# A change to a kernel

A Trainium2 kernel in raw Bass. Each change is traced through the code before it is run; then its result is given, and at the end why.

## The inputs

The reference program's inputs, by name, type and shape:

~~~text
x: float32 [1354, 512]
adj: float32 [1354, 1354]
L0_gnn_weight: float32 [512, 512]
L0_gnn_bias: float32 [512]
L0_ffn_norm_w: float32 [512]
L0_ffn_w_macro: float32 [4, 512]
L0_ffn_w_micro: float32 [4, 2, 512]
L0_ffn_w1: float32 [8, 1024, 512]
L0_ffn_w2: float32 [8, 512, 1024]
~~~

## The kernel

This version passes the check below. Parts that the changes do not touch are left out, as marked.

~~~python
from contextlib import ExitStack
import concourse.bass as bass
from concourse import mybir
from concourse.alu_op_type import AluOpType as ALU
ACT = mybir.ActivationFunctionType
AX = mybir.AxisListType
F32 = mybir.dt.float32
F32R = mybir.dt.float32r
BF16 = mybir.dt.bfloat16
I32 = mybir.dt.int32
U32 = mybir.dt.uint32
P = 128
# ... lines 13 to 15 left out
LOOPS = 2
HALF = 512
def adj_ffn_program(nc, x, adj_t, gnn_w, gnn_b, norm_w, w_route, w1, w2, out):
    N, D = out.shape
    n_tiles = x.shape[0] // P
    last_rows = N - (n_tiles - 1) * P
    E, _, _, F = w1.shape
    G = w_route.shape[2] - E
    PICK = E // G
    KD = D // P
    KF = F // P
    HALVES = F // HALF
    CHUNKS = 2 * KD
    CW = F
    REGION = (n_tiles + 1) * P
    ROW = D + 1 + E
    GT = 4
# ... lines 33 to 40 stand in the diff
            return ctx.enter_context(nc.sbuf_tensor(name, shape, dt))
        def psum(name, shape):
            return ctx.enter_context(nc.psum_tensor(name, shape, F32))
        def sem(name):
            return ctx.enter_context(nc.semaphore(name))
        def dram(name, shape):
# ... lines 47 to 53 stand in the diff
        odd_area = weights[:, 1, :, :].rearrange("p a b -> p (a b)")
        sup = [even_area[:, h * n_tiles * D:(h + 1) * n_tiles * D] for h in range(2)]
        gw0 = 2 * n_tiles * D
        gw = [even_area[:, gw0 + h * KD * D:gw0 + (h + 1) * KD * D] for h in range(2)]
        adj = [[odd_area[:, (2 * b + h) * ADJ:(2 * b + h + 1) * ADJ] for h in range(2)] for b in range(2)]
        adj_raw = [raw[:, b * ADJ:(b + 1) * ADJ] for b in range(2)]
        XR = 4
# ... lines 61 to 66 stand in the diff
        zn = sb("zn", [P, 2, GT, ROW], F32)
        hidden = sb("hidden", [P, F], F32)
        xin = sb("xin", [P, ROW], F32)
        xT = [sb(f"xT_{h}", [P, KD * P], F32R) for h in ("hi", "lo")]
        hT = [sb(f"hT_{h}", [P, KF * P], F32R) for h in ("hi", "lo")]
        y_out = sb("y_out", [P, D], F32)
        y_row = sb("y_row", [P, 1], U32)
        zT = [y_out, sb("zT", [P, KD * P], F32)]
        w_norm = sb("w_norm", [P, D], F32)
        bias = xin[:, 0:D]
        ident = sb("ident", [P, P], F32)
        before = sb("before", [P, P], BF16)
        ones = sb("ones", [P, P], BF16)
        wr = sb("wr", [P, KD, G + E], F32)
        tok = sb("tok", [P, n_tiles + 1], F32)
# ... lines 82 to 86 left out
        eps_rms = sb("eps_rms", [P, 1], F32)
# ... lines 88 to 91 left out
        sumsq = sb("sumsq", [P, LOOPS * n_tiles], F32)
        rms = sb("rms", [P, LOOPS * n_tiles], F32)
        rrms = sb("rrms", [P, LOOPS * n_tiles], F32)
        lg = sb("lg", [P, GT, G + E], F32)
        gt_ = sb("gt", [P, GT, G, G], F32)
        eq_ = sb("eq", [P, GT, G, G], F32)
# ... lines 98 to 105 left out
        esum = sb("esum", [P, GT], F32)
        num = sb("num", [P, GT, G], F32)
        den = sb("den", [P, GT], F32)
        lv = sb("lv", [P, GT, G], F32)
# ... lines 110 to 116 stand in the diff
        n_f = sb("n_f", [1, E], F32)
# ... lines 118 to 122 left out
        pad_table = [sb(f"pad_table{L}", [1, E], I32) for L in range(LOOPS)]
# ... lines 124 to 126 left out
        ht_ps = psum("ht_ps", [P, 2, HALF])
# ... lines 128 to 150 stand in the diff
        s_step = sem("vector_steps")
# ... lines 152 to 163 left out
        s_adjl = sem("adj_lo_made")
# ... lines 165 to 170 stand in the diff
        s_znT = sem("zn_turned")
        s_zT = sem("zT_copied")
        s_lg = sem("logits_made")
        s_lgt = sem("logits_taken")
# ... lines 175 to 178 left out
        s_slot = sem("slots_made")
        s_table = sem("tables_made")
        s_padt = sem("pad_tile_made")
        s_wh = sem("weight_hi_made")
        s_wl = sem("weight_lo_made")
# ... lines 184 to 194 left out
        s_y = sem("y_summed")
# ... lines 196 to 202 stand in the diff
        def w2_part(par, h, kf):
            c0 = KD * CW + kf * D
            return weights[:, par, h, c0:c0 + D]
# ... lines 206 to 209 left out
        def table_value(eng, L, e):
            cell = tile_table[L][0:1, e:e + 1] if isinstance(e, int) else tile_table[L][0:1, bass.ds(e, 1)]
            least = (e if isinstance(e, int) else 1) + E * L
            return eng.value_load(cell, min_val=least, max_val=4 * n_tiles * LOOPS)
        def experts(eng, L, tile):
# ... lines 215 to 227 left out
            start = table_value(eng, L, E - 3)
# ... lines 229 to 244 stand in the diff
        @block.sync
        def _(sp):
            def load_x(i):
                if i >= XR:
                    sp.wait_ge(s_xn, i - XR + 1)
                sp.dma_start(x_raw[i % XR], x[i * P:(i + 1) * P, :]).then_inc(s_x[i % XR], 16)
# ... lines 251 to 254 left out
            def load_residual(i):
                b = i % 2
# ... lines 257 to 264 stand in the diff
                if i == 0:
                    sp.dma_start(gw_raw.rearrange("p (k n) -> p k n", k=KD),
# ... lines 267 to 269 left out
            sp.dma_start(bias, gnn_b.partition_broadcast(P)).then_inc(s_const, 16)
            sp.dma_start(w_norm[:], norm_w.partition_broadcast(P)).then_inc(s_const, 16)
            sp.dma_start(wr[:], w_route.rearrange("k p n -> p k n")).then_inc(s_const, 16)
            for i in range(XR, n_tiles):
                load_x(i)
            load_residual(0)
            load_residual(1)
# ... lines 277 to 335 stand in the diff
            pool.iota(tok_i, [[P, n_tiles + 1]], base=0, channel_multiplier=1)
# ... lines 337 to 364 stand in the diff
            def split_hi(dst, src, ready):
                act.copy(dst, src).then_inc(ready, 1)
            def std_of(i):
                act.wait_ge(s_var, i + 1)
                act.activation(std[:, i:i + 1], mv[:, i, 1:2], ACT.Sqrt, bias=eps_ln[:, 0:1]).then_inc(s_std, 1)
            def adj_hi(i):
                act.wait_ge(s_adj[i % 2], 16 * (i // 2 + 1))
# ... lines 372 to 383 stand in the diff
                    act.wait_ge(s_lg, n - 1)
                act.copy(zT[n % 2][:], turn_ps[n % 2][:]).then_inc(s_zT, 1)
            def exps(Q, nt):
                act.wait_ge(s_exi, Q + 1)
                act.activation(ex[:, 0:nt, :], ex_in[:, 0:nt, :], ACT.Exp).then_inc(s_exo, 1)
            def load_chunk(en, c):
                w, k = (w1, c) if c < KD else (w2, c - KD)
                src = w[en, k] if isinstance(en, int) else w[bass.ds(en, 1), k, :, :].rearrange("a p n -> p (a n)")
                act.dma_start(raw_chunk(c), src).then_inc(s_raw[c], 16)
# ... lines 393 to 403 stand in the diff
                    if j >= 2:
                        act.wait_ge(s_sup, j - 1)
                    split_hi(hT[0][:, j % 2 * D:(j % 2 + 1) * D], turn_ps[j % 2][:], s_xnh)
# ... lines 407 to 430 stand in the diff
                act.wait_ge(s_raw[c], 16)
                split_hi(chunk(0, 0, c), raw_chunk(c), s_wh)
                act.wait_ge(s_wl, c + 1)
# ... lines 434 to 451 stand in the diff
                    split_hi(xT[0][:], xt_ps[:], s_xh)
                def tile(g, e, par, first, prev, start):
                    more = first and not (L == LOOPS - 1 and isinstance(e, int) and e == E - 1)
                    load = first and not (L == LOOPS - 1 and isinstance(e, int) and e >= E - 2)
                    en = e + E * L
                    def next_hi(c):
                        act.wait_ge(s_raw[c], 16 * (en + 2) if isinstance(en, int) else en * 16 + 32)
# ... lines 459 to 467 left out
                    for half in range(HALVES):
                        act.wait_ge(s_h, g * HALVES + (half + 1))
# ... lines 470 to 476 left out
                    if load:
                        for c in range(KD):
                            act.wait_ge(s_wl, en * CHUNKS + (CHUNKS + c + 1))
                            load_chunk((e + 2) % E if isinstance(e, int) else e + 2, c)
                    for half in range(HALVES):
                        act.wait_ge(s_ht, g * HALVES + (half + 1))
                        split_hi(hT[0][:, half * HALF:(half + 1) * HALF], ht_ps[:, half, :], s_hh)
                    if more:
# ... lines 485 to 493 stand in the diff
        def _(pe):
            def turn(dst, src, kd0, n, ready):
                for k in range(n):
                    m = pe.transpose(dst[:, k * P:(k + 1) * P], src[:, (kd0 + k) * P:(kd0 + k + 1) * P], ident[:])
                m.then_inc(ready, 1)
            def product(dst, pairs, ready):
                for k, ((ah, al), (bh, bl)) in enumerate(pairs):
                    pe.matmul(dst, ah, bh, start=(k == 0), stop=False)
# ... lines 502 to 519 stand in the diff
                pe.wait_ge(s_mask, Q + 1)
                pe.matmul(rk_ps[:, 0:(nt + 1) * E], before[:], mask[:, 0:nt + 1, :].rearrange("p t e -> p (t e)"),
                          start=True, stop=True)
                for t in range(nt):
# ... lines 524 to 528 left out
            for i in range(n_tiles + 1):
# ... lines 530 to 534 left out
                if i >= 1:
# ... lines 536 to 541 left out
                    c0 = j % 2 * D
# ... lines 543 to 546 left out
            for i in range(n_tiles + 4):
                if i < n_tiles:
                    pe.wait_ge(s_adjl, i + 1)
                    if i >= 2:
                        pe.wait_ge(s_x1, i - 1)
                    product(h_ps[:, i % 2, :],
                            [([adj[i % 2][h][:, j * P:(j + 1) * P] for h in range(2)],
                              [sup[h][:, j * D:(j + 1) * D] for h in range(2)]) for j in range(n_tiles)], s_conv)
# ... lines 555 to 574 stand in the diff
                    pe.wait_ge(s_xin, g * 16 + 16 * (L + 1))
                    turn(xt_ps, xin, 0, KD, s_xt)
                def y_product(nxt, par, chunks):
                    pe.wait_ge(s_wl, chunks)
                    pe.wait_ge(s_yt, nxt)
                    for half in range(HALVES):
                        pe.wait_ge(s_hl, nxt * HALVES + (half + 1))
# ... lines 582 to 587 left out
                def tile(g, e, par, first, prev, start):
                    en = e + E * L
                    if first:
                        pe.wait_ge(s_wl, en * CHUNKS + KD)
# ... lines 592 to 599 left out
                    for half in range(HALVES):
                        pe.wait_ge(s_silu, g * HALVES + (half + 1))
                        turn(ht_ps[:, half, :], hidden, half * KD, KD, s_ht)
                turn_x(table_value(pe, L, 0))
                ended = experts(pe, L, tile)
                y_product(ended, (E - 1) % 2, E * (L + 1) * CHUNKS)
        @block.vector
        def _(dve):
            steps = [0]
            def step(ins):
                steps[0] += 1
                ins.then_inc(s_step, 1)
                dve.wait_ge(s_step, steps[0])
            def lo(dst, src, hi, ready):
                dve.tensor_tensor(dst, src, hi.bitcast(F32), ALU.subtract).then_inc(ready, 1)
            def moments(i, src):
                step(dve.bn_stats(stats[:, i, :], src))
                dve.bn_aggr(mv[:, i, :], stats[:, i, :]).then_inc(s_var, 1)
            def normalise(i, dst, src, ready):
                dve.wait_ge(s_std, i + 1)
                step(dve.reciprocal(rstd[:, i:i + 1], std[:, i:i + 1]))
                dve.tensor_scalar(dst, src, mv[:, i, 0:1], rstd[:, i:i + 1], ALU.subtract,
                                  ALU.mult).then_inc(ready, 1)
# ... lines 623 to 642 stand in the diff
                u = lg[:, t_, G:].rearrange("p t (g k) -> p t g k", k=PICK)
                step(dve.tensor_reduce(top[:, t_], macro, AX.X, ALU.max))
                step(dve.tensor_tensor(d1[:, t_, :], u[:, :, :, 0], u[:, :, :, 1], ALU.subtract))
# ... lines 646 to 657 stand in the diff
                step(dve.tensor_tensor(flat_g(gt_), flat_g(gt_), flat_g(eq_), ALU.add))
                step(dve.tensor_reduce(rank[:, t_, :], gt_[:, t_, :, :], AX.X, ALU.add))
                dve.tensor_tensor(pick[:, t_, :, 0], u[:, :, :, 0], u[:, :, :, 1], ALU.is_ge)
                step(dve.tensor_tensor(pick[:, t_, :, 1], u[:, :, :, 0], u[:, :, :, 1], ALU.is_lt))
                for s in range(2):
                    ins = dve.scalar_tensor_tensor(
                        out=chosen[s][:, t_, :].rearrange("p t (g k) -> p (t g) k", k=PICK),
                        in0=bc(rank[:, t_, :].rearrange("p t g -> p (t g)").unsqueeze(2), [P, nt * G, PICK]),
                        scalar=float(s), in1=pick[:, t_, :, :].rearrange("p t g k -> p (t g) k"),
                        op0=ALU.is_equal, op1=ALU.mult)
                step(ins)
                dve.memset(mask[:, nt, :], 0.0)
                full = nt - 1 if tiles[-1] == n_tiles - 1 else nt
                ins = dve.tensor_tensor(mask[:, 0:full, :], chosen[0][:, 0:full, :], chosen[1][:, 0:full, :], ALU.add)
                if full < nt:
                    step(dve.tensor_tensor(placed[0][:, full, :], chosen[0][:, full, :], chosen[1][:, full, :],
                                           ALU.add))
                    ins = dve.tensor_scalar(mask[:, full, :], placed[0][:, full, :], valid[:, 0:1], None, ALU.mult)
# ... lines 676 to 682 stand in the diff
                step(dve.scalar_tensor_tensor(out=num[:, t_, :], in0=rank[:, t_, :], scalar=2.0, in1=ex[:, t_, 0:G],
                                              op0=ALU.is_lt, op1=ALU.mult))
                step(dve.tensor_reduce(den[:, t_], num[:, t_, :], AX.X, ALU.add))
                step(dve.scalar_tensor_tensor(out=den[:, t_], in0=esum[:, t_], scalar=EPS, in1=den[:, t_],
                                              op0=ALU.mult, op1=ALU.add))
                step(dve.reciprocal(den[:, t_], den[:, t_]))
                step(dve.tensor_scalar(lv[:, t_, :], ex[:, t_, G:], EPS, 1.0 + EPS, ALU.mult, ALU.add))
                step(dve.reciprocal(lv[:, t_, :], lv[:, t_, :]))
                step(dve.tensor_tensor(num[:, t_, :], num[:, t_, :], bc(den[:, t_].unsqueeze(2), [P, nt, G]),
# ... lines 692 to 700 stand in the diff
                    ins = dve.tensor_tensor(placed[s][:, t_, :], place[:, t_, :], chosen[s][:, t_, :], ALU.mult)
                step(ins)
                for s in range(2):
# ... lines 704 to 710 stand in the diff
                step(dve.tensor_scalar(n_i[:], n_f[:], float(P - 1), None, ALU.add))
                step(dve.tensor_scalar(n_t[:], n_i[:], P.bit_length() - 1, None, ALU.logical_shift_right))
                step(dve.tensor_scalar(pre[0][:, 4:], n_t[:], 1.0, None, ALU.max))
                for k in range(3):
                    step(dve.tensor_tensor(pre[k + 1][:, 4:], pre[k][:, 4:], pre[k][:, 4 - 2 ** k:4 + E - 2 ** k],
                                           ALU.add))
                dve.tensor_copy(tile_table[L][:, 0:1], tiles_before[:])
# ... lines 718 to 725 stand in the diff
            for k in range(4):
# ... lines 727 to 739 left out
            dve.nop().then_inc(s_yt, 1)
# ... lines 741 to 749 stand in the diff
                if i < n_tiles:
# ... lines 751 to 753 left out
                if i >= 1:
# ... lines 755 to 757 left out
                    lo(hT[1][:, c], turn_ps[j % 2][:], hT[0][:, c], s_xnl)
                    if j >= 1:
# ... lines 760 to 795 stand in the diff
                lo(chunk(1, par, c), raw_chunk(c), chunk(0, par, c), s_wl)
# ... lines 797 to 816 stand in the diff
                        weight_lo(0, c, 0)
# ... lines 818 to 823 left out
                def take_y(nxt):
# ... lines 825 to 827 left out
                    dve.tensor_scalar(y_out[:], y_ps[:], meta_y[:, 1:2], None, ALU.mult).then_inc(s_yt, 1)
                def tile(g, e, par, first, prev, start):
# ... lines 830 to 847 left out
                    for half in range(HALVES):
                        c = slice(half * HALF, (half + 1) * HALF)
                        dve.wait_ge(s_hh, g * HALVES + (half + 1))
# ... lines 851 to 856 left out
                dve.wait_ge(s_meta, first_tile + (L + 1))
# ... lines 858 to 868 stand in the diff
    from concourse.bass_utils import run_bass_kernel_spmd
    x, adj, w1, w2 = (np.asarray(a) for a in (x, adj, L0_ffn_w1, L0_ffn_w2))
    N, D = x.shape
    E, F, _ = w1.shape
# ... lines 873 to 892 left out
~~~

## The check

Each version is built for the chip and then run in the instruction-level simulator with its race detector on. The run must end, and the outputs must be finite and agree with the reference within bounds. A version can fail by a data race, a semaphore race, a deadlock, NaN or inf, wrong values, a read of memory that it has not written, or a refusal by the build. The simulator fills memory that was never written with NaN and refuses most reads of bytes that still belong to an earlier tile. The race detector takes semaphore waits and drains, with what follows from them, as order. Queue order serves between TensorE's matmuls and transposes, except in the row-tile case below; on another engine it does not order a compute instruction's write after an earlier compute instruction's read, whatever the distance. It also counts as data races, when nothing orders them, two engines on one PSUM bank and 32-partition quadrant, reads included; two matmuls from different row tiles of one tiling mode into one bank and quadrant; and two Pool instructions in which different Q7 cores both read or both write the same 16 partitions, the cores being counted from each operand's start partition. A wait on an engine's compute instruction covers its earlier compute instructions. Most reads of SBUF or PSUM bytes last written under another tensor's name are refused, padding included.

## Change 1, to the kernel above

~~~diff
--- before.py
+++ after.py
@@ -33,8 +33,7 @@
     groups = [list(range(a, min(a + GT, n_tiles))) for a in range(0, n_tiles, GT)]
     NQ = len(groups)
     ADJ = n_tiles * P
-    FLAT = N * D // P
-    PIECE = FLAT // 4
+    assert NQ == 3 and len(groups[-1]) * ROW <= 2 * F
     N_LN = 2 * n_tiles
     with ExitStack() as ctx:
         def sb(name, shape, dt):
@@ -47,7 +46,7 @@
             return nc.dram_tensor(name, shape, F32, kind="Internal").ap()
         regions = dram("regions", (E * REGION, ROW))
         z_rows = dram("z_rows", (n_tiles * P + P, D))
-        x1_rows = dram("x1_rows", (n_tiles * P, D))
+        sum_rows = dram("sum_rows", (n_tiles * P + P, D))
         weights = sb("weights", [P, 2, 2, CHUNKS * CW], F32R)
         raw = sb("raw", [P, CHUNKS * CW], F32)
         even_area = weights[:, 0, :, :].rearrange("p a b -> p (a b)")
@@ -61,6 +60,9 @@
         x_raw = [raw[:, 2 * ADJ + b * D:2 * ADJ + (b + 1) * D] for b in range(XR)]
         gw_raw = raw[:, 2 * ADJ + XR * D:2 * ADJ + (XR + KD) * D]
         col0 = 2 * ADJ + (XR + KD) * D
+        z_buf = [raw[:, CHUNKS * CW - (2 - b) * D:CHUNKS * CW - (1 - b) * D] for b in range(2)]
+        LATE = CHUNKS - 2
+        raw_rows = raw[:, LATE * CW:]
         diff = raw[:, col0:col0 + P].bitcast(I32)
         tok_i = raw[:, col0 + P:col0 + P + n_tiles + 1].bitcast(I32)
         base_i = raw[:, col0 + 2 * P:col0 + 2 * P + E].bitcast(I32)
@@ -110,7 +112,7 @@
         place = sb("place", [P, GT, E], F32)
         placed = [sb(f"placed{s}", [P, GT, E], F32) for s in range(2)]
         slot_f = sb("slot_f", [P, 2, GT], F32)
-        slots = [sb(f"slots{b}", [P, 2, GT], U32) for b in range(2)]
+        slots = [sb(f"slots{q}", [P, 2, GT], U32) for q in range(NQ)]
         meta_next = sb("meta_next", [P, 1 + E], F32)
         meta_tile = sb("meta_tile", [P, 1 + E], F32)
         meta_y = sb("meta_y", [P, 2], F32)
@@ -128,23 +130,23 @@
         lg_ps = psum("lg_ps", [P, HALF])
         rk_ps = psum("rk_ps", [P, HALF])
         turn_ps = [xt_ps, y_ps]
+        logit_ps = [lg_ps, ht_ps[:, 1, :]]
         rk = rk_ps[:, 0:(GT + 1) * E].rearrange("p (t e) -> p t e", e=E)
         s_gw = sem("gw_loaded")
         s_const = sem("const_loaded")
         s_x = [sem(f"x_loaded{b}") for b in range(XR)]
         s_adj = [sem(f"adj_loaded{b}") for b in range(2)]
         s_res = [sem(f"residual_loaded{b}") for b in range(2)]
-        s_x1st = [sem(f"x1_stored{b}") for b in range(2)]
+        s_sumst = [sem(f"sum_stored{b}") for b in range(2)]
         s_zst = [sem(f"z_stored{b}") for b in range(2)]
-        s_zin = [sem(f"z_loaded{b}") for b in range(2 * GT)]
+        s_zin = [sem(f"z_loaded{i}") for i in range(n_tiles)]
         s_padz = sem("pad_rows_cleared")
         s_pad = sem("pads_filled")
-        s_disp = [sem(f"dispatched{b}") for b in range(2)]
+        s_disp = [sem(f"dispatched{q}") for q in range(NQ)]
         s_xin = sem("xin_loaded")
         s_raw = [sem(f"chunk_loaded{c}") for c in range(CHUNKS)]
-        s_added = sem("y_added")
-        s_fx = sem("x1_reloaded")
-        s_fz = [sem(f"z_reloaded{k}") for k in range(4)]
+        s_zadd = sem("y_added_to_z")
+        s_sumadd = sem("y_added_to_sum")
         s_out = sem("out_stored")
         s_iota = sem("iotas_made")
         s_made = sem("constants_made")
@@ -165,6 +167,7 @@
         s_conv = sem("convolution_summed")
         s_x1 = sem("x1_made")
         s_z = sem("z_made")
+        s_sum = sem("x1_plus_z_made")
         s_ss = sem("squares_summed")
         s_rms = sem("rms_made")
         s_zn = sem("zn_made")
@@ -196,7 +199,6 @@
         s_yt = sem("y_taken")
         s_begun = sem("y_adding")
         s_yf = sem("y_out_free")
-        s_final = sem("final_added")
         def w1_part(par, h, kd, half):
             c0 = kd * CW + half * HALF
             return weights[:, par, h, c0:c0 + HALF]
@@ -229,16 +231,12 @@
             for e in range(E - 3, E):
                 start = one(e, e % 2, start, True)
             return start
-        def dispatched(b, below):
-            return sum(2 * 16 * len(groups[q % NQ]) for q in range(below) if q % 2 == b)
-        def z_loads(Q, t):
-            return sum(q % 2 == Q % 2 and t < len(groups[q % NQ]) for q in range(NQ, Q + 1))
-        def flat(rows):
-            return rows.rearrange("r c -> (r c)").rearrange("(p f) -> p f", p=P)
-        def z_flat(k):
-            if k < 2:
-                return raw[:, FLAT + k * PIECE:FLAT + (k + 1) * PIECE]
-            return zn[:].rearrange("p a t c -> p (a t c)")[:, (k - 2) * PIECE:(k - 1) * PIECE]
+        def rows_buffer(L, q, t, c0=0, c1=ROW):
+            if q < 2 or L == 0:
+                return zn[:, q % 2, t, c0:c1]
+            return raw_rows[:, t * ROW + c0:t * ROW + c1]
+        def dispatched(q, L):
+            return 2 * 16 * len(groups[q]) * (L + 1)
         def rows_of(t):
             return last_rows if t == n_tiles - 1 else P
         block = ctx.enter_context(nc.Block())
@@ -257,8 +255,7 @@
                 if i < 2:
                     sp.wait_ge(s_xnT, n_tiles)
                 else:
-                    sp.wait_ge(s_x1st[b], 16 * (i // 2))
-                    sp.wait_ge(s_z, i - 1)
+                    sp.wait_ge(s_sumst[b], 16 * (i // 2))
                 sp.dma_start(hidden[:, b * D:(b + 1) * D], x[i * P:(i + 1) * P, :]).then_inc(s_res[b], 16)
             for i in range(XR):
                 load_x(i)
@@ -277,59 +274,59 @@
             for i in range(n_tiles):
                 if i + 2 < n_tiles:
                     load_adj(i + 2)
-                sp.wait_ge(s_x1, i + 1)
-                sp.dma_start(x1_rows[i * P:(i + 1) * P, :], hidden[:, i % 2 * D:(i % 2 + 1) * D]
-                             ).then_inc(s_x1st[i % 2], 16)
                 sp.wait_ge(s_z, i + 1)
-                sp.dma_start(z_rows[i * P:(i + 1) * P, :], zn[:, i // GT % 2, i % GT, 0:D]
-                             ).then_inc(s_zst[i % 2], 16)
+                sp.dma_start(z_rows[i * P:(i + 1) * P, :], z_buf[i % 2]).then_inc(s_zst[i % 2], 16)
+                sp.wait_ge(s_sum, i + 1)
+                sp.dma_start(sum_rows[i * P:(i + 1) * P, :], hidden[:, i % 2 * D:(i % 2 + 1) * D]
+                             ).then_inc(s_sumst[i % 2], 16)
                 if i + 2 < n_tiles:
                     load_residual(i + 2)
             for L in range(LOOPS):
                 if L > 0:
-                    sp.wait_ge(s_added, ended * 16)
+                    sp.wait_ge(s_zadd, ended * 16)
                     for q, tiles in enumerate(groups):
-                        Q = NQ * L + q
+                        if q == 2:
+                            sp.wait_ge(s_wl, (E * L + 1) * CHUNKS)
                         for t, i in enumerate(tiles):
-                            if t == 0:
-                                sp.wait_ge(s_disp[Q % 2], dispatched(Q % 2, Q))
-                            sp.dma_start(zn[:, Q % 2, t, 0:D], z_rows[i * P:(i + 1) * P, :]
-                                         ).then_inc(s_zin[Q % 2 * GT + t], 16)
+                            sp.dma_start(rows_buffer(L, q, t, 0, D), z_rows[i * P:(i + 1) * P, :]
+                                         ).then_inc(s_zin[i], 16)
                 sp.wait_ge(s_padt, L + 1)
                 if L == 0:
-                    sp.dma_start(z_rows[n_tiles * P:, :], hidden[:, 0:D]).then_inc(s_padz, 16)
+                    for rows in (z_rows, sum_rows):
+                        sp.dma_start(rows[n_tiles * P:, :], zn[:, 1, 0, 0:D]).then_inc(s_padz, 16)
+                def fill_pads(e):
+                    cell = pad_table[L][0:1, e:e + 1] if isinstance(e, int) else pad_table[L][0:1, bass.ds(e, 1)]
+                    first_pad = sp.value_load(cell, min_val=0, max_val=(E - 1) * REGION + N)
+                    sp.dma_start(regions[bass.ds(first_pad, P), :], zn[:, 1, 0, :]).then_inc(s_pad, 16)
                 sp.wait_ge(s_table, L + 1)
-                for e in range(E):
-                    first_pad = sp.value_load(pad_table[L][0:1, e:e + 1], min_val=0, max_val=(E - 1) * REGION + N)
-                    sp.dma_start(regions[bass.ds(first_pad, P), :], hidden[:, 0:ROW]).then_inc(s_pad, 16)
-                sp.wait_ge(s_pad, 16 * E * (L + 1))
-                sp.wait_ge(s_padz, 16)
-                for b in range(2):
-                    sp.wait_ge(s_disp[b], dispatched(b, NQ * (L + 1)))
+                fill_pads(0)
+                sp.wait_ge(s_padz, 32)
+                for q in range(NQ):
+                    sp.wait_ge(s_disp[q], dispatched(q, L))
                 def load_tile(g, e, par, first, prev, start):
                     if prev or L > 0:
                         sp.wait_ge(s_xt, g + L)
                         sp.wait_ge(s_meta, g + L)
+                    if first:
+                        sp.wait_ge(s_pad, e * 16 + 16 * (E * L + 1))
                     row = e * REGION if first else e * REGION + (g - start) * P
                     if not isinstance(row, int):
                         row = nc.s_assert_within(row, 0, (E - 1) * REGION + ADJ, skip_runtime_bounds_check_because=
                                                  "g is one of the expert's tiles, of which there are at most n_tiles")
                     src = regions[row:row + P, :] if isinstance(row, int) else regions[bass.ds(row, P), :]
                     sp.dma_start(xin[:], src).then_inc(s_xin, 16)
+                    if first and not (isinstance(e, int) and e == E - 1):
+                        fill_pads(e + 1)
                 ended = experts(sp, L, load_tile)
                 load_tile(ended, E - 1, 1, True, True, ended)
-            sp.wait_ge(s_wl, LOOPS * E * CHUNKS)
-            sp.dma_start(raw[:, 0:FLAT], flat(x1_rows[0:N, :])).then_inc(s_fx, 16)
-            sp.wait_ge(s_added, ended * 16)
-            for k in range(4):
-                sp.dma_start(z_flat(k), flat(z_rows[0:N, :])[:, k * PIECE:(k + 1) * PIECE]).then_inc(s_fz[k], 16)
-            for k in range(4):
-                sp.wait_ge(s_final, k + 1)
-                sp.dma_start(flat(out)[:, k * PIECE:(k + 1) * PIECE], raw[:, k * PIECE:(k + 1) * PIECE]
+            sp.wait_ge(s_sumadd, ended * 16)
+            for k in range(2):
+                sp.dma_start(out[k * N // 2:(k + 1) * N // 2, :], sum_rows[k * N // 2:(k + 1) * N // 2, :]
                              ).then_inc(s_out, 16)
-            sp.wait_ge(s_x1st[0], 16 * ((n_tiles + 1) // 2))
-            sp.wait_ge(s_x1st[1], 16 * (n_tiles // 2))
-            sp.wait_ge(s_out, 64)
+            for b in range(2):
+                sp.wait_ge(s_zst[b], 16 * ((n_tiles + 1 - b) // 2))
+                sp.wait_ge(s_sumst[b], 16 * ((n_tiles + 1 - b) // 2))
+            sp.wait_ge(s_out, 32)
         @block.gpsimd
         def _(pool):
             pool.iota(diff, [[1, P]], base=0, channel_multiplier=-1)
@@ -337,28 +334,32 @@
             pool.iota(base_i, [[REGION, E]], base=0, channel_multiplier=0).then_inc(s_iota, 1)
             for L in range(LOOPS):
                 for q, tiles in enumerate(groups):
-                    Q = NQ * L + q
-                    pool.wait_ge(s_slot, Q + 1)
+                    pool.wait_ge(s_slot, NQ * L + q + 1)
                     for t, i in enumerate(tiles):
                         n = rows_of(i)
                         for s in range(2):
                             pool.indirect_dma_start(
-                                regions, bass.IndirectOffsetOnAxis(ap=slots[Q % 2][0:n, s, t:t + 1], axis=0),
-                                zn[0:n, Q % 2, t, :], None).then_inc(s_disp[Q % 2], 16)
+                                regions, bass.IndirectOffsetOnAxis(ap=slots[q][0:n, s, t:t + 1], axis=0),
+                                rows_buffer(L, q, t)[0:n, :], None).then_inc(s_disp[q], 16)
                 if L == 0:
-                    pool.wait_ge(s_padz, 16)
+                    pool.wait_ge(s_padz, 32)
                     for b in range(2):
                         pool.wait_ge(s_zst[b], 16 * ((n_tiles + 1 - b) // 2))
+                        pool.wait_ge(s_sumst[b], 16 * ((n_tiles + 1 - b) // 2))
                 pool.wait_ge(s_table, L + 1)
                 first_tile = table_value(pool, L, 0)
                 ended = table_value(pool, L, E)
+                last = L + 1 == LOOPS
                 with pool.Fori(first_tile, ended) as g:
                     pool.wait_ge(s_yt, g + 2)
                     pool.sem_inc(s_begun)
-                    pool.indirect_dma_start(
-                        z_rows, bass.IndirectOffsetOnAxis(ap=y_row[:, 0:1], axis=0),
-                        y_out[:], None, compute_op=ALU.add).then_inc(s_added, 16)
-                    pool.wait_ge(s_added, g * 16 + 16)
+                    for rows, added in [(sum_rows, s_sumadd)] if last else [(z_rows, s_zadd), (sum_rows, s_sumadd)]:
+                        pool.indirect_dma_start(
+                            rows, bass.IndirectOffsetOnAxis(ap=y_row[:, 0:1], axis=0),
+                            y_out[:], None, compute_op=ALU.add).then_inc(added, 16)
+                    if not last:
+                        pool.wait_ge(s_zadd, g * 16 + 16)
+                    pool.wait_ge(s_sumadd, g * 16 + 16)
                     pool.nop().then_inc(s_yf, 1)
         @block.scalar
         def _(act):
@@ -372,12 +373,14 @@
                 if i >= 2:
                     act.wait_ge(s_conv, i - 1)
                 split_hi(adj[i % 2][0], adj_raw[i % 2], s_adjh)
-            def rms_of(n, buf, t):
-                act.activation(ht_ps[:, 0, :], zn[:, buf, t, 0:D], ACT.Square,
-                               accum_out=sumsq[:, n:n + 1]).then_inc(s_ss, 1)
-                act.wait_ge(s_ss, n + 1)
-                act.activation(rms[:, n:n + 1], sumsq[:, n:n + 1], ACT.Sqrt, scale=1.0 / D,
-                               bias=eps_rms[:, 0:1]).then_inc(s_rms, 1)
+            def square(n, src):
+                if n >= 1:
+                    act.wait_ge(s_ss, n)
+                act.activation(ht_ps[:, 0, :], src, ACT.Square, accum_out=sumsq[:, n:n + 1]).then_inc(s_ss, 1)
+            def root(n, count):
+                act.wait_ge(s_ss, n + count)
+                act.activation(rms[:, n:n + count], sumsq[:, n:n + count], ACT.Sqrt, scale=1.0 / D,
+                               bias=eps_rms[:, 0:1]).then_inc(s_rms, count)
             def copy_zT(n):
                 act.wait_ge(s_znT, n + 1)
                 if n >= 2:
@@ -393,11 +396,10 @@
             act.wait_ge(s_gw, 16)
             split_hi(gw[0], gw_raw, s_gwh)
             act.wait_ge(s_made, 1)
+            std_of(0)
             for i in range(n_tiles + 1):
-                if i < n_tiles:
-                    std_of(i)
-                if i in (2, 4):
-                    adj_hi(i // 2 - 1)
+                if i + 1 < n_tiles:
+                    std_of(i + 1)
                 if i >= 1:
                     j = i - 1
                     act.wait_ge(s_xnT, j + 1)
@@ -407,24 +409,32 @@
                     if j >= 1:
                         act.wait_ge(s_sup, j)
                         split_hi(sup[0][:, (j - 1) * D:j * D], h_ps[:, (j - 1) % 2, :], s_suph)
+                if i in (3, 6):
+                    adj_hi(i // 3 - 1)
             act.wait_ge(s_sup, n_tiles)
             split_hi(sup[0][:, (n_tiles - 1) * D:], h_ps[:, (n_tiles - 1) % 2, :], s_suph)
             for i in range(n_tiles + 4):
-                if i >= 1 and i + 1 < n_tiles:
-                    adj_hi(i + 1)
+                if i + 2 < n_tiles:
+                    adj_hi(i + 2)
                 if i < n_tiles:
                     std_of(n_tiles + i)
-                if i == n_tiles - 1:
+                if i == n_tiles - 2:
                     act.wait_ge(s_adjl, n_tiles)
-                    for c in range(CHUNKS):
+                    for c in range(CHUNKS - 1):
                         load_chunk(0, c)
-                if 2 <= i < n_tiles + 2:
-                    copy_zT(i - 2)
+                if i == n_tiles:
+                    act.wait_ge(s_sum, n_tiles)
+                    for b in range(2):
+                        act.wait_ge(s_zst[b], 16 * ((n_tiles + 1 - b) // 2))
+                    load_chunk(0, CHUNKS - 1)
+                if 1 <= i < n_tiles + 1:
+                    copy_zT(i - 1)
                 if i < n_tiles:
                     act.wait_ge(s_z, i + 1)
-                    rms_of(i, i // GT % 2, i % GT)
+                    square(i, z_buf[i % 2])
+                    root(i, 1)
                 for q, tiles in enumerate(groups):
-                    if i == tiles[-1] + 4:
+                    if i == tiles[-1] + 2:
                         exps(q, len(tiles))
             act.wait_ge(s_conv, n_tiles)
             for c in range(CHUNKS):
@@ -434,18 +444,25 @@
                 load_chunk(1, c)
             for L in range(LOOPS):
                 if L > 0:
-                    for i in range(n_tiles + 4):
-                        n = n_tiles * L + i
-                        if 1 <= i < n_tiles + 1:
-                            copy_zT(n - 1)
-                        if i < n_tiles:
-                            Q = NQ * L + i // GT
-                            k = Q % 2 * GT + i % GT
-                            act.wait_ge(s_zin[k], 16 * z_loads(Q, i % GT))
-                            rms_of(n, Q % 2, i % GT)
-                        for q, tiles in enumerate(groups):
-                            if i == tiles[-1] + 4:
-                                exps(NQ * L + q, len(tiles))
+                    n0 = n_tiles * L
+                    for q, tiles in enumerate(groups):
+                        for t, i in enumerate(tiles):
+                            act.wait_ge(s_zin[i], 16 * L)
+                            square(n0 + i, rows_buffer(L, q, t, 0, D))
+                            if i >= GT:
+                                copy_zT(n0 + i - GT)
+                        root(n0 + tiles[0], len(tiles))
+                    waiting = list(range(NQ))
+                    for i in range(n_tiles - GT, n_tiles):
+                        while groups[waiting[0]][-1] + 2 <= i:
+                            q = waiting.pop(0)
+                            exps(NQ * L + q, len(groups[q]))
+                        copy_zT(n0 + i)
+                    for q in waiting:
+                        exps(NQ * L + q, len(groups[q]))
+                    act.wait_ge(s_disp[2], dispatched(2, L))
+                    for c in range(LATE, CHUNKS):
+                        load_chunk(1, c)
                 act.wait_ge(s_table, L + 1)
                 def x_hi(g):
                     act.wait_ge(s_xt, g + (L + 1))
@@ -485,9 +502,12 @@
                         for c in range(KD, CHUNKS):
                             next_hi(c)
                     if load:
-                        for c in range(KD, CHUNKS):
+                        for c in range(KD, LATE if isinstance(e, int) and e == E - 1 else CHUNKS):
                             act.wait_ge(s_wl, en * CHUNKS + (CHUNKS + c + 1))
                             load_chunk((e + 2) % E if isinstance(e, int) else e + 2, c)
+                if L == 0:
+                    for b in range(2):
+                        act.wait_ge(s_sumst[b], 16 * ((n_tiles + 1 - b) // 2))
                 x_hi(table_value(act, L, 0))
                 experts(act, L, tile)
         @block.tensor
@@ -502,18 +522,18 @@
                     pe.matmul(dst, ah, bl, start=False, stop=False)
                     m = pe.matmul(dst, al, bh, start=False, stop=(k == len(pairs) - 1))
                 m.then_inc(ready, 1)
-            def turn_zn(n, buf, t):
+            def turn_zn(n, q, t):
                 pe.wait_ge(s_zn, n + 1)
                 if n >= 2:
                     pe.wait_ge(s_zT, n - 1)
-                turn(turn_ps[n % 2], zn[:, buf, t, :], 0, KD, s_znT)
+                turn(turn_ps[n % 2], rows_buffer(n // n_tiles, q, t), 0, KD, s_znT)
             def logits(n, Q, t):
                 pe.wait_ge(s_zT, n + 1)
-                if t == 0 and Q > 0:
-                    pe.wait_ge(s_lgt, Q)
+                if t == 0 and Q > 1:
+                    pe.wait_ge(s_lgt, Q - 1)
                 c0 = t * (G + E)
                 for k in range(KD):
-                    m = pe.matmul(lg_ps[:, c0:c0 + G + E], zT[n % 2][:, k * P:(k + 1) * P], wr[:, k, :],
+                    m = pe.matmul(logit_ps[Q % 2][:, c0:c0 + G + E], zT[n % 2][:, k * P:(k + 1) * P], wr[:, k, :],
                                   start=(k == 0), stop=(k == KD - 1))
                 m.then_inc(s_lg, 1)
             def ranks(Q, nt):
@@ -555,20 +575,20 @@
                 if 2 <= i < n_tiles + 2:
                     logits(i - 2, (i - 2) // GT, (i - 2) % GT)
                 if 1 <= i < n_tiles + 1:
-                    turn_zn(i - 1, (i - 1) // GT % 2, (i - 1) % GT)
+                    turn_zn(i - 1, (i - 1) // GT, (i - 1) % GT)
                 for q, tiles in enumerate(groups):
-                    if i == tiles[-1] + 4:
+                    if i == tiles[-1] + 3:
                         ranks(q, len(tiles))
             for L in range(LOOPS):
                 if L > 0:
                     for i in range(n_tiles + 4):
                         n = n_tiles * L + i
                         if i < n_tiles:
-                            turn_zn(n, (NQ * L + i // GT) % 2, i % GT)
+                            turn_zn(n, i // GT, i % GT)
                         if 1 <= i < n_tiles + 1:
                             logits(n - 1, NQ * L + (i - 1) // GT, (i - 1) % GT)
                         for q, tiles in enumerate(groups):
-                            if i == tiles[-1] + 4:
+                            if i == tiles[-1] + 3:
                                 ranks(NQ * L + q, len(tiles))
                 pe.wait_ge(s_table, L + 1)
                 def turn_x(g):
@@ -623,20 +643,19 @@
             def adj_lo(i):
                 dve.wait_ge(s_adjh, i + 1)
                 lo(adj[i % 2][1], adj_raw[i % 2], adj[i % 2][0], s_adjl)
-            def make_zn(n, buf, t):
-                dve.wait_ge(s_rms, n + 1)
-                step(dve.reciprocal(rrms[:, n:n + 1], rms[:, n:n + 1]))
-                z = zn[:, buf, t, 0:D]
-                dve.scalar_tensor_tensor(out=z, in0=z, scalar=rrms[:, n:n + 1], in1=w_norm[:], op0=ALU.mult,
+            def make_zn(n, dst, src):
+                dve.scalar_tensor_tensor(out=dst, in0=src, scalar=rrms[:, n:n + 1], in1=w_norm[:], op0=ALU.mult,
                                          op1=ALU.mult).then_inc(s_zn, 1)
+            def rrms_of(n, count):
+                dve.wait_ge(s_rms, n + count)
+                step(dve.reciprocal(rrms[:, n:n + count], rms[:, n:n + count]))
             def bc(ap, shape):
                 return ap.broadcast_to(shape)
             def route_a(Q, tiles):
                 nt = len(tiles)
-                buf = Q % 2
                 t_ = slice(0, nt)
                 dve.wait_ge(s_lg, n_tiles * (Q // NQ) + tiles[-1] + 1)
-                dve.tensor_copy(lg[:, t_, :].rearrange("p t e -> p (t e)"), lg_ps[:, 0:nt * (G + E)]
+                dve.tensor_copy(lg[:, t_, :].rearrange("p t e -> p (t e)"), logit_ps[Q % 2][:, 0:nt * (G + E)]
                                 ).then_inc(s_lgt, 1)
                 dve.wait_ge(s_lgt, Q + 1)
                 macro = lg[:, t_, 0:G]
@@ -646,12 +665,10 @@
                 dve.tensor_tensor(ex_in[:, t_, 0:G], macro, bc(top[:, t_].unsqueeze(2), [P, nt, G]), ALU.subtract)
                 dve.scalar_tensor_tensor(out=ex_in[:, t_, G:], in0=d1[:, t_, :], scalar=-1.0, in1=d1[:, t_, :],
                                          op0=ALU.mult, op1=ALU.min).then_inc(s_exi, 1)
-                for t in range(nt):
-                    other = bc(lg[:, t, 0:G].unsqueeze(1), [P, G, G])
-                    own = bc(lg[:, t, 0:G].unsqueeze(2), [P, G, G])
-                    dve.tensor_tensor(gt_[:, t, :, :], other, own, ALU.is_gt)
-                    ins = dve.tensor_tensor(eq_[:, t, :, :], other, own, ALU.is_equal)
-                step(ins)
+                other = bc(macro.unsqueeze(2), [P, nt, G, G])
+                own = bc(macro.unsqueeze(3), [P, nt, G, G])
+                dve.tensor_tensor(gt_[:, t_, :, :], other, own, ALU.is_gt)
+                step(dve.tensor_tensor(eq_[:, t_, :, :], other, own, ALU.is_equal))
                 flat_g = lambda a: a[:, t_, :, :].rearrange("p t g k -> p t (g k)")
                 low = bc(lower[:].rearrange("p g k -> p (g k)").unsqueeze(1), [P, nt, G * G])
                 step(dve.tensor_tensor(flat_g(eq_), flat_g(eq_), low, ALU.mult))
@@ -676,7 +693,7 @@
                 ins.then_inc(s_mask, 1)
             def route_b(Q, tiles):
                 nt = len(tiles)
-                buf = Q % 2
+                L, q = divmod(Q, NQ)
                 t_ = slice(0, nt)
                 dve.wait_ge(s_exo, Q + 1)
                 step(dve.tensor_reduce(esum[:, t_], ex[:, t_, 0:G], AX.X, ALU.add))
@@ -692,9 +709,9 @@
                                        ALU.mult))
                 step(dve.tensor_tensor(num[:, t_, :], num[:, t_, :], lv[:, t_, :], ALU.mult))
                 for t, i in enumerate(tiles):
-                    dve.tensor_tensor(zn[:, buf, t, D + 1:].rearrange("p (g k) -> p g k", k=PICK),
+                    dve.tensor_tensor(rows_buffer(L, q, t, D + 1).rearrange("p (g k) -> p g k", k=PICK),
                                       bc(num[:, t, :].unsqueeze(2), [P, G, PICK]), pick[:, t, :, :], ALU.mult)
-                dve.tensor_copy(zn[:, buf, t_, D:D + 1].rearrange("p t a -> p (t a)"), tok[:, tiles[0]:tiles[-1] + 1])
+                    dve.tensor_copy(rows_buffer(L, q, t, D, D + 1), tok[:, i:i + 1])
                 dve.wait_ge(s_rank, Q + 1)
                 step(dve.tensor_tensor(place[:, t_, :], rk[:, t_, :], bc(base[:].unsqueeze(1), [P, nt, E]), ALU.add))
                 for s in range(2):
@@ -704,7 +721,7 @@
                     ins = dve.tensor_reduce(slot_f[:, s, t_], placed[s][:, t_, :], AX.X, ALU.add)
                 step(ins)
                 step(dve.tensor_tensor(base[:], base[:], rk[:, nt, :], ALU.add))
-                dve.tensor_copy(slots[buf][:, :, t_], slot_f[:, :, t_]).then_inc(s_slot, 1)
+                dve.tensor_copy(slots[q][:, :, t_], slot_f[:, :, t_]).then_inc(s_slot, 1)
             def tables(L):
                 step(dve.tensor_copy(pad_table[L][:], base[0:1, :]))
                 step(dve.tensor_tensor(n_f[:], base[0:1, :], base0[0:1, :], ALU.subtract))
@@ -718,8 +735,9 @@
                 step(dve.tensor_scalar(tile_table[L][:, 1:], pre[3][:, 4:], tiles_before[:, 0:1], None, ALU.add))
                 dve.tensor_tensor(tiles_before[:], tiles_before[:], pre[3][:, 3 + E:], ALU.add).then_inc(s_table, 1)
             def pad_tile(L):
-                step(dve.memset(hidden[:, 0:ROW], 0.0))
-                dve.tensor_copy(hidden[:, D:D + 1], tok[:, n_tiles:n_tiles + 1]).then_inc(s_padt, 1)
+                dve.wait_ge(s_disp[1], dispatched(1, L))
+                step(dve.memset(zn[:, 1, 0, :], 0.0))
+                dve.tensor_copy(zn[:, 1, 0, D:D + 1], tok[:, n_tiles:n_tiles + 1]).then_inc(s_padt, 1)
             dve.memset(ones[:], 1.0)
             dve.memset(eps_ln[:], LN_EPS)
             dve.memset(eps_rms[:], RMS_EPS)
@@ -741,9 +759,9 @@
             dve.nop().then_inc(s_yf, 1)
             dve.nop().then_inc(s_hl, HALVES)
             for i in range(n_tiles + 1):
-                if i < n_tiles:
-                    dve.wait_ge(s_x[i % XR], 16 * (i // XR + 1))
-                    moments(i, x_raw[i % XR])
+                for j in range(i if i == 0 else i + 1, min(i + 2, n_tiles)):
+                    dve.wait_ge(s_x[j % XR], 16 * (j // XR + 1))
+                    moments(j, x_raw[j % XR])
                 if i == 0:
                     dve.wait_ge(s_gwh, 1)
                     lo(gw[1], gw_raw, gw[0], s_gwl)
@@ -760,36 +778,37 @@
                         c = slice((j - 1) * D, j * D)
                         dve.wait_ge(s_suph, j)
                         lo(sup[1][:, c], h_ps[:, (j - 1) % 2, :], sup[0][:, c], s_supl)
-                if i in (3, 5):
-                    adj_lo((i - 3) // 2)
+                if i in (4, 7):
+                    adj_lo(i // 3 - 1)
             c = slice((n_tiles - 1) * D, n_tiles * D)
             dve.wait_ge(s_suph, n_tiles)
             lo(sup[1][:, c], h_ps[:, (n_tiles - 1) % 2, :], sup[0][:, c], s_supl)
             dve.wait_ge(s_const, 48)
             for i in range(n_tiles + 4):
-                if 1 <= i < n_tiles + 1:
-                    j = i - 1
-                    dve.wait_ge(s_zst[j % 2], 16 * (j // 2 + 1))
-                    make_zn(j, j // GT % 2, j % GT)
                 if i < n_tiles:
                     half = hidden[:, i % 2 * D:(i % 2 + 1) * D]
+                    z = z_buf[i % 2]
                     dve.wait_ge(s_conv, i + 1)
                     dve.wait_ge(s_res[i % 2], 16 * (i // 2 + 1))
                     step(dve.tensor_tensor(half, h_ps[:, i % 2, :], half, ALU.add))
                     dve.tensor_tensor(half, half, bias, ALU.add).then_inc(s_x1, 1)
                     dve.wait_ge(s_x1, i + 1)
                     moments(n_tiles + i, half)
-                if i >= 1 and i + 1 < n_tiles:
-                    adj_lo(i + 1)
-                if i < n_tiles:
-                    Q = i // GT
-                    if Q >= 2 and i % GT == 0:
-                        dve.wait_ge(s_disp[Q % 2], dispatched(Q % 2, Q))
-                    normalise(n_tiles + i, zn[:, Q % 2, i % GT, 0:D], half, s_z)
+                    if i + 2 < n_tiles:
+                        adj_lo(i + 2)
+                    if i >= 2:
+                        dve.wait_ge(s_zst[i % 2], 16 * (i // 2))
+                    normalise(n_tiles + i, z, half, s_z)
+                    dve.wait_ge(s_z, i + 1)
+                    rrms_of(i, 1)
+                    if i % GT == 0 and i // GT == 2:
+                        dve.wait_ge(s_disp[0], dispatched(0, 0))
+                    make_zn(i, rows_buffer(0, i // GT, i % GT, 0, D), z)
+                    dve.tensor_tensor(half, half, z, ALU.add).then_inc(s_sum, 1)
                 for q, tiles in enumerate(groups):
+                    if i == tiles[-1] + 2:
+                        route_a(q, tiles)
                     if i == tiles[-1] + 3:
-                        route_a(q, tiles)
-                    if i == tiles[-1] + 4:
                         route_b(q, tiles)
             def weight_lo(par, c, en):
                 dve.wait_ge(s_wh, en * CHUNKS + (c + 1))
@@ -797,20 +816,18 @@
             for L in range(LOOPS):
                 if L > 0:
                     step(dve.tensor_copy(base[:], base0[:]))
-                    for i in range(n_tiles + 4):
-                        n = n_tiles * L + i
-                        if i < n_tiles:
-                            make_zn(n, (NQ * L + i // GT) % 2, i % GT)
-                        for q, tiles in enumerate(groups):
-                            if i == tiles[-1] + 3:
-                                route_a(NQ * L + q, tiles)
-                            if i == tiles[-1] + 4:
-                                route_b(NQ * L + q, tiles)
+                    for q in range(NQ + 2):
+                        if q < NQ:
+                            n = n_tiles * L + groups[q][0]
+                            rrms_of(n, len(groups[q]))
+                            for t in range(len(groups[q])):
+                                make_zn(n + t, rows_buffer(L, q, t, 0, D), rows_buffer(L, q, t, 0, D))
+                        if q >= 2:
+                            route_b(NQ * L + q - 2, groups[q - 2])
+                        if 1 <= q <= NQ:
+                            route_a(NQ * L + q - 1, groups[q - 1])
                 tables(L)
                 dve.wait_ge(s_table, L + 1)
-                if L == 0:
-                    for b in range(2):
-                        dve.wait_ge(s_x1st[b], 16 * ((n_tiles + 1 - b) // 2))
                 pad_tile(L)
                 if L == 0:
                     for c in range(CHUNKS):
@@ -858,11 +875,6 @@
                 dve.tensor_copy(meta_tile[:], meta_next[:]).then_inc(s_moved, 1)
                 ended = experts(dve, L, tile)
                 take_y(ended)
-            dve.wait_ge(s_fx, 16)
-            for k in range(4):
-                dve.wait_ge(s_fz[k], 16)
-                part = raw[:, k * PIECE:(k + 1) * PIECE]
-                dve.tensor_tensor(part, part, z_flat(k), ALU.add).then_inc(s_final, 1)
 def kernel(x, adj, L0_gnn_weight, L0_gnn_bias, L0_ffn_norm_w, L0_ffn_w_macro, L0_ffn_w_micro, L0_ffn_w1, L0_ffn_w2):
     import numpy as np
     import concourse.bacc as bacc
~~~

### Trace

1. Hunks in order.
- The head adds an assert of `NQ == 3` and drops `FLAT`/`PIECE`.
- `sum_rows` replaces `x1_rows` in DRAM.
- `z_buf`, `LATE` and `raw_rows` become views of `raw`.
- `slots` goes from two buffers to NQ.
- `logit_ps` alternates between `lg_ps` and bank 1 of `ht_ps`.
- Semaphores: `s_sumst`, `s_sum`, `s_zadd` and `s_sumadd` arrive; `s_x1st`, `s_added`, `s_fx`, `s_fz` and `s_final` go; `s_zin` is per tile and `s_disp` per group.
- `rows_buffer` puts group 2 of loop 1 in `raw_rows`.
- SP stores z and x1+z, fills the pads from `zn[:, 1, 0]` one expert at a time, and copies `sum_rows` to `out`.
- Pool adds y to `z_rows` and `sum_rows` in loop 0, and to `sum_rows` only in loop 1.
- ACT splits `rms_of` into `square` and `root`, and loads the late chunks separately.
- PE uses `logit_ps` and issues the ranks one trip earlier.
- DVE merges normalise, zn and sum into one trip, broadcasts over tiles in `route_a`, and moves the pad tile. The final add is gone.

2. Sizes. `turn(ht_ps[:, half, :], hidden, half * KD, KD, s_ht)` fills HALF = 512 columns with KD blocks, so KD = 4 and D = 512. With two halves, F = 1024, CHUNKS = 8 and `raw` has 8192 columns. `z_buf` is then 7168..8191, exactly chunk 7. `raw_rows` is 6144..8191, chunks 6 and 7. The assert allows at most three tiles in the last group, so `n_tiles` is 9 to 11. At 11, col0 = 2816 + 4096 = 6912, and `base_i` starts at 7168 inside `z_buf[0]`. It is a constant of the setup, which DVE passes before the `s_made` and convolution work; the reading line itself is left out.

3. Can chunk 7's load overwrite `z_buf` too early? At `i == n_tiles` ACT waits `s_sum` for all tiles (DVE reads finished) and both `s_zst` (stores finished). `square` precedes `s_rms`, which DVE awaits before `s_sum`. All three readers are covered.

4. Reuse of `z_buf` in loop 0, trip i = 2: DVE waits `s_zst[0]` for 16. Trip 0's DVE reads, `make_zn` and the sum, lie before `wait_ge(s_res[0], 32)`. SP issues that residual load only after `sp.wait_ge(s_sum, 1)`, so those reads are finished. The store of `hidden` is ordered against its reload by `s_sumst`.

5. `zn` at tile 8 is buffer 0 again. `dve.wait_ge(s_disp[0], dispatched(0, 0))` needs the slots of group 0, made by `route_b` at trip 6, before trip 8. There is no cycle here.

6. PSUM: `square` writes bank 0 of `ht_ps`, while odd-Q logits write bank 1. Q = 2 reuses `lg_ps` after `s_lgt` >= 1, the taking of Q = 0; Q = 5 waits for 4, the taking of Q = 3. In loop 1 the earlier readers of bank 1, the hT splits, precede `y_product`'s `s_hl` wait. No conflict appears in the banks.

7. Deadlock in loop 1, with 11 tiles. ACT squares tiles 0-3 and takes root 0, squares 4-7 while copying zT 0-3 and takes root 1, then squares 8-10 while copying 4-6 and takes root 2. DVE makes zn 0-3; zn 4-7 and `route_a(3)`; zn 8-10, `route_b(3)` and `route_a(4)`. `exps(3)` comes at i = 7 and needs only `route_a(3)`. PE ranks of Q = 3 come at trip 6, after turn 6 and logits 5, which need zT 4 and 5, copied before root 2. `route_a(4)` needs logits 7, which needs zT 7, copied before `exps(4)` at i = 9. The chain advances to the end.

8. Late chunks. SP loads group 2 into `raw_rows` after `s_wl` >= (E + 1) * 8, so expert 0's raw chunks are consumed. At e = E - 1 of loop 0 only chunks 4 and 5 of the second half are refilled. ACT loads 6 and 7 after `s_disp[2]` reaches its loop-1 count. `s_raw` still rises once per expert.

9. `z_rows` in loop 1 is read after `sp.wait_ge(s_zadd, ended * 16)`, all its adds landed. `out` waits `s_sumadd` at the final `ended * 16`. Since both loops add to `sum_rows`, that count is exact.

10. The old `s_added` wait also did a second job: it showed that `y_out` had been read. Who uses `y_out` next? `zT = [y_out, ...]`, so `act.copy(zT[n % 2][:], ...)` writes it for every even n. In loop 0 Pool now issues two DMAs from `y_out`, one to `z_rows` (`s_zadd`) and one to `sum_rows` (`s_sumadd`).

11. Take the last tile of loop 0, g = ended - 1. Pool issues both adds, waits both counts, then increments `s_yf`. SP waits only `s_zadd` for ended * 16 and loads z of loop 1. ACT waits `s_zin[0]`, squares and roots; DVE waits `s_rms` and makes zn; PE turns and increments `s_znT`. `copy_zT(n)` then waits only `s_znT` and `s_lg`. The first even n in loop 1 is tile 0 or tile 1, so it overwrites `y_out` with no wait on `s_sumadd` on this path.

12. Might completion of the z add imply that the sum add has read `y_out`? The sum add is issued second. The Trainium skill's DMA page states that two DMAs through one engine are not ordered; a later descriptor's completion covers only earlier reads, and nothing orders DMAs across the 16 engines. `s_zadd` is the earlier DMA, so it says nothing about the later one.

13. Might `s_yf` close it? Pool does raise it after `s_sumadd`. `take_y` precedes Pool's last add because Pool waits `s_yt`, so a wait there cannot cover that add without a cycle. The printed DVE prefix of loop 1 goes from `base` straight to `rrms_of`, with no `s_yf`. Pool's loop-1 dispatch follows the adds but first needs slots, which come after all group-0 logits and so after the even copies. PE reaches `turn_zn` with only `s_zn` and `s_zT`. No path remains.

14. Remaining places. Pads: `load_tile` waits for each expert's `s_pad` count, and the source `zn[:, 1, 0]` is written after `s_disp[1]`. In loop 1 it is reloaded after all of loop 0's pad counts. The 4-D broadcasts in `route_a` keep [P, nt, G, G]. `hidden` is protected from ACT's later use by both `s_sumst` waits.

15. Ranking: the certain fault is the unordered pair on `y_out`, the last loop-0 add into `sum_rows` reading it and loop 1's first even `copy_zT` writing it. The order is missing on every schedule, so a race detector should report it even if the DMA usually finishes in time. Nothing met earlier was found broken. The forecast is a data race.

Verdict before the run: it fails with a data race (chance of passing: 6 in 100).

### Result

The version failed with a data race.

~~~text
RaceCondition: Single-core race (core 0)
WRITE(y_out) without proper synchronization with prior op READ(y_out) that updates y_added_to_sum to 384, but this WRITE only waited on y_added_to_sum >= 368. The prior op is SDMA packets on SWDGE queue 0 (qPoolDynamic) engines 0,1,2,3,4,5,6,7,8,9,10,11,12,13,14,15 (#69 on engine 0).
Prior Instruction I-1111 :  PL DMACopy out=[dt.float32@sum_rows_set:[[512, 1536], [1, 512]]] in=[dt.float32@y_out_set:[[512, 128], [1, 512]], dt.uint32@y_row_set:[[1, 128], [1, 1]], R[Pool_last_index_1109]] queue=qPoolDynamic mode=Copy oob_is_err=True cce_op=AluOpType.add single_packet=False ant_dge_precooked=False  update:S[y_added_to_sum]+=16
Current Instruction I-2243 : ACT TensorCopy wait:S[logits_made]>=11 out=[dt.float32@y_out_set:[[512, 128], [1, 512]]] in=[dt.float32@xt_ps_set:[[512, 128], [1, 512]]]  update:S[zT_copied]++1
~~~

## Trying a fix

Steps 10 to 13 found it: `y_added_to_sum` reaches 384 with loop 0's 24th add, while ACT's `copy_zT(12)`, the write to `y_out` at `logits_made` >= 11, is covered to 368 only. SP must wait for both adds before the reloads that release that copy.

~~~diff
--- before.py
+++ after.py
@@ -285,4 +285,5 @@
                 if L > 0:
                     sp.wait_ge(s_zadd, ended * 16)
+                    sp.wait_ge(s_sumadd, ended * 16)
                     for q, tiles in enumerate(groups):
                         if q == 2:
~~~

The new wait stands before every z load of loop 1, and ACT reaches `copy_zT(12)` only after `s_zin` waits on such loads, so the last read of `y_out` is ordered. Pool's loop 0 adds need nothing from SP's loop 1, so no cycle arises. Later increments of `s_sumadd` follow the counted ones through Pool's own wait. The remaining risk is a second fault that this race hid in loop 1. Chance of passing: 86 in 100.

The patched version passed the check.

The run confirms the added wait and shows no second fault; it does not test each hunk alone, and the patched version was not run on a chip. The patch cures the fault. It gives up the overlap of loop 1's z reloads with loop 0's last add into `sum_rows`. "SP must wait for both adds" is too strict: ACT could wait for the same count before loop 1's first even `copy_zT`.

## Why change 1 failed

The rule comes from the code and the message: a write to `y_out` needs an order after each DMA that reads it. The kernel before the change had one add from `y_out` per tile, so SP's wait on `s_added` for `ended * 16` covered every such DMA of loop 0, and through `s_zin` it also held ACT's copies.

On a chip the hazard is real: the Trainium skill's DMA page says that nothing orders DMAs across the 16 engines, so the first add's completion does not show that the second has read its source. An overwritten `y_out` would put wrong rows into `sum_rows`. How often the overlap would occur there is not run.

The trace in hindsight. The forecast of a data race was right, and by the real cause. Steps 10 to 13 decided it, and they hold. Step 11's "tile 0 or tile 1" becomes tile 1, since `sum_rows` has 1536 rows and `n_tiles` is therefore 11.

One detail of step 1 is false: `LATE` is the number `CHUNKS - 2`, not a view of `raw`; nothing later rests on it. Step 2 took F = 1024 from `ht_ps` and the halves, and its view of where `base_i` is read rested on left-out lines. The doubts closed in steps 3 to 9 and 14 agree with the pass of the patched version, which adds only one wait. The trace named no second fault, and the run showed none.

To carry over. When one DMA out of a buffer becomes two with separate semaphores, check that each later overwrite of that buffer, under its alias too, is ordered after the reads of both DMAs, for which waits on both counts are enough; the first DMA's completion says nothing of the second.
